# Output staging tile and its store semaphore: from one per batch to one shared by all chunks

A Trainium2 kernel in raw Bass, reviewed for correctness before it was run.

## The reference

~~~python
import numpy as np
import jax
import jax.numpy as jnp
def _softmax(x, axis=-1):
    return jax.nn.softmax(x, axis=axis)
def _gelu(x):
    return jax.nn.gelu(x, approximate=True)
def _silu(x):
    return jax.nn.silu(x)
def _sigmoid(x):
    return jax.nn.sigmoid(x)
def _layernorm(x, axis=-1, eps=1e-05):
    m = jnp.mean(x, axis=axis, keepdims=True)
    v = jnp.var(x, axis=axis, keepdims=True)
    return (x - m) / jnp.sqrt(v + eps)
def _scatter_add(tgt, idx, src, axis=0):
    return tgt.at[idx].add(src)
def _segment_sum(src, seg, n):
    return jax.ops.segment_sum(src, seg, n)
kernel_name = 'mk_seq_postln_d1_jaxref_r4_80e6c5'
def setup_inputs(seed: int=0):
    np.random.seed(seed)
    _w = jnp.asarray
    def _L0_attn_setup():
        import jax, jax.numpy as jnp
        import numpy as np
        N_EMBD = 256
        N_HEAD = 16
        HEAD_SIZE = N_EMBD // N_HEAD
        B, T = (8, 1024)
        EPS = 0.001
        key = jax.random.key(seed)
        k1, k2, k3 = jax.random.split(key, 3)
        x = jax.random.normal(k1, (B, T, N_EMBD), dtype=jnp.float32)
        Wqkv = jax.random.normal(k2, (3 * N_EMBD, N_EMBD), dtype=jnp.float32) * 0.02
        bqkv = jnp.zeros((3 * N_EMBD,), dtype=jnp.float32)
        Wproj = jax.random.normal(k3, (N_EMBD, N_EMBD), dtype=jnp.float32) * 0.02
        bproj = jnp.zeros((N_EMBD,), dtype=jnp.float32)
        scale = jnp.asarray(1.0 / np.sqrt(HEAD_SIZE), dtype=jnp.float32)
        return {'x': x, 'Wqkv': Wqkv, 'bqkv': bqkv, 'Wproj': Wproj, 'bproj': bproj, 'scale': scale}
    _L0_attn_in = _L0_attn_setup()
    def _L0_ffn_setup():
        import jax, jax.numpy as jnp
        import numpy as np
        B, S, N_EMBD = (4, 1024, 256)
        HIDDEN = 4 * N_EMBD
        M_BITS_FC = 3
        M_BITS_PROJ = 3
        BLOCK_K = 32
        def block_quant(v, m_bits, bk):
            *lead, K = v.shape
            vb = v.reshape(*lead, K // bk, bk)
            amax = jnp.max(jnp.abs(vb), axis=-1, keepdims=True)
            tiny = jnp.asarray(2.0 ** (-126), v.dtype)
            e = jnp.floor(jnp.log2(jnp.maximum(amax, tiny)))
            scale = jnp.exp2(e - m_bits)
            q = jnp.round(vb / scale) * scale
            q = vb + jax.lax.stop_gradient(q - vb)
            return q.reshape(v.shape)
        def lowprec_linear(x, w, b, m_bits, bk):
            xq = block_quant(x, m_bits, bk)
            wq = block_quant(w, m_bits, bk)
            return jnp.einsum('bsk,nk->bsn', xq, wq) + b
        key = jax.random.key(seed)
        k0, k1, k2 = jax.random.split(key, 3)
        x = jax.random.normal(k0, (B, S, N_EMBD), jnp.float32)
        w_fc = jax.random.normal(k1, (HIDDEN, N_EMBD), jnp.float32) * (1.0 / np.sqrt(N_EMBD))
        b_fc = jnp.zeros((HIDDEN,), jnp.float32)
        w_proj = jax.random.normal(k2, (N_EMBD, HIDDEN), jnp.float32) * (1.0 / np.sqrt(HIDDEN))
        b_proj = jnp.zeros((N_EMBD,), jnp.float32)
        return {'x': x, 'w_fc': w_fc, 'b_fc': b_fc, 'w_proj': w_proj, 'b_proj': b_proj}
    _L0_ffn_in = _L0_ffn_setup()
    _d = {'L0_attn_x': _L0_attn_in['x'], 'L0_attn_Wqkv': _L0_attn_in['Wqkv'], 'L0_attn_bqkv': _L0_attn_in['bqkv'], 'L0_attn_Wproj': _L0_attn_in['Wproj'], 'L0_attn_bproj': _L0_attn_in['bproj'], 'L0_attn_scale': _L0_attn_in['scale'], 'L0_ffn_w_fc': _L0_ffn_in['w_fc'], 'L0_ffn_b_fc': _L0_ffn_in['b_fc'], 'L0_ffn_w_proj': _L0_ffn_in['w_proj'], 'L0_ffn_b_proj': _L0_ffn_in['b_proj']}
    _x0 = _d['L0_attn_x']
    _d['L0_attn_x'] = jax.random.normal(jax.random.fold_in(jax.random.key(seed), 1), (2, 2048, 256), dtype=_x0.dtype)
    del _x0
    return _d
def reference(L0_attn_x, L0_attn_Wqkv, L0_attn_bqkv, L0_attn_Wproj, L0_attn_bproj, L0_attn_scale, L0_ffn_w_fc, L0_ffn_b_fc, L0_ffn_w_proj, L0_ffn_b_proj):
    def _L0_attn_ref(x, Wqkv, bqkv, Wproj, bproj, scale):
        import jax, jax.numpy as jnp
        import numpy as np
        N_EMBD = 256
        N_HEAD = 16
        HEAD_SIZE = N_EMBD // N_HEAD
        B, T = (8, 1024)
        EPS = 0.001
        Bsz, Tlen, C = x.shape
        H, D = (N_HEAD, HEAD_SIZE)
        qkv = jnp.einsum('btc,ec->bte', x, Wqkv) + bqkv
        q, k, v = jnp.split(qkv, 3, axis=-1)
        q = q.reshape(Bsz, Tlen, H, D) * scale
        k = k.reshape(Bsz, Tlen, H, D) * scale
        v = v.reshape(Bsz, Tlen, H, D)
        q = jax.nn.elu(q) + 1.0
        k = jax.nn.elu(k) + 1.0
        kv = k * v
        k_cumsum = jnp.cumsum(k, axis=1)
        kv_cumsum = jnp.cumsum(kv, axis=1)
        denom = jnp.einsum('bthd,bthd->bth', q, k_cumsum)
        denom = jnp.clip(denom, EPS, None)[..., None]
        y = q * kv_cumsum / denom
        y = y.reshape(Bsz, Tlen, C)
        return jnp.einsum('btc,ec->bte', y, Wproj) + bproj
    def _L0_ffn_ref(x, w_fc, b_fc, w_proj, b_proj):
        import jax, jax.numpy as jnp
        import numpy as np
        B, S, N_EMBD = (4, 1024, 256)
        HIDDEN = 4 * N_EMBD
        M_BITS_FC = 3
        M_BITS_PROJ = 3
        BLOCK_K = 32
        def block_quant(v, m_bits, bk):
            *lead, K = v.shape
            vb = v.reshape(*lead, K // bk, bk)
            amax = jnp.max(jnp.abs(vb), axis=-1, keepdims=True)
            tiny = jnp.asarray(2.0 ** (-126), v.dtype)
            e = jnp.floor(jnp.log2(jnp.maximum(amax, tiny)))
            scale = jnp.exp2(e - m_bits)
            q = jnp.round(vb / scale) * scale
            q = vb + jax.lax.stop_gradient(q - vb)
            return q.reshape(v.shape)
        def lowprec_linear(x, w, b, m_bits, bk):
            xq = block_quant(x, m_bits, bk)
            wq = block_quant(w, m_bits, bk)
            return jnp.einsum('bsk,nk->bsn', xq, wq) + b
        h = lowprec_linear(x, w_fc, b_fc, M_BITS_FC, BLOCK_K)
        h = jax.nn.gelu(h, approximate=False)
        return lowprec_linear(h, w_proj, b_proj, M_BITS_PROJ, BLOCK_K)
    x = L0_attn_x
    x = _layernorm(x + _L0_attn_ref(x, L0_attn_Wqkv, L0_attn_bqkv, L0_attn_Wproj, L0_attn_bproj, L0_attn_scale), axis=-1)
    x = _layernorm(x + _L0_ffn_ref(x, L0_ffn_w_fc, L0_ffn_b_fc, L0_ffn_w_proj, L0_ffn_b_proj), axis=-1)
    return x
_drawn_inputs = setup_inputs
def setup_inputs(seed=0):
    import zlib
    import numpy as np
    out = dict(_drawn_inputs(seed))
    spreads = {'L0_attn_bqkv': (0.0, 0.1),
     'L0_attn_bproj': (0.0, 0.1),
     'L0_ffn_b_fc': (0.0, 0.1),
     'L0_ffn_b_proj': (0.0, 0.1)}
    factors = {'L0_attn_Wqkv': 4.485}
    for name, (base, spread) in spreads.items():
        noise = np.random.default_rng([zlib.crc32(name.encode()), seed]).standard_normal(out[name].shape)
        drawn = base * np.exp(spread * noise) if base else spread * noise
        out[name] = jnp.asarray(drawn.astype(out[name].dtype))
    for name, factor in factors.items():
        out[name] = (out[name] * factor).astype(out[name].dtype)
    return out
~~~

## The kernel before

This version passed the check below.

~~~python
from contextlib import ExitStack
import concourse.bass as bass
from concourse import mybir
F32 = mybir.dt.float32
BF16 = mybir.dt.bfloat16
U32 = mybir.dt.uint32
ALU = mybir.AluOpType
ACT = mybir.ActivationFunctionType
AX_X = mybir.AxisListType.X
P = 128
HEADS = 16
LN_EPS = 1e-5
DEN_EPS = 1e-3
BLOCK_K = 32
MANTISSA = 3
EXPONENT_BITS = 0x7F800000
TINY = 2.0 ** -126
ROUNDER = 1.5 * 2.0 ** (23 - MANTISSA)
def wait(engine, sem, value):
    if isinstance(value, int) and value <= 0:
        return
    engine.wait_ge(sem, value)
def block_kernel(nc, x, Wqkv, bqkv, Wproj, bproj, scale, w_fc, b_fc, w_pr, b_pr, out):
    BATCH, T, C = x.shape
    HID = w_fc.shape[0]
    CC = C // P
    TILES = 4
    TOK = TILES * P
    ROUNDS = T // TOK
    CHUNKS = BATCH * ROUNDS
    E = 3 * C // P
    HC = HID // P
    HALF = HID // 2
    HD = C // HEADS
    HPC = P // HD
    XB = C // BLOCK_K
    HB = HID // BLOCK_K
    assert BATCH == 2 and CC == 2 and E == 6 and HALF == 512 and TOK == 512
    BIAS_LOADS = 5
    x_d = x.rearrange("b (r t p) c -> b r p t c", t=TILES, p=P)
    out_d = out.rearrange("b (r t p) c -> b r p t c", t=TILES, p=P)
    with ExitStack() as ctx:
        def sb(name, shape, dt=F32):
            return ctx.enter_context(nc.sbuf_tensor(name, shape, dt))
        def bank(name):
            return ctx.enter_context(nc.psum_tensor(name, [P, 512], F32))
        def sem(name):
            return ctx.enter_context(nc.semaphore(name))
        ident = sb("ident", [P, P])
        ident16 = sb("ident16", [P, P], BF16)
        headmask = sb("headmask", [P, CC, HEADS])
        ones3 = sb("ones3", [3, P], BF16)
        minus_half = sb("minus_half", [P, TILES])
        Wqkv_sb = sb("Wqkv_sb", [P, E, C])
        WqkvT = sb("WqkvT", [P, CC, 3 * C])
        Wproj_sb = sb("Wproj_sb", [P, CC, C])
        WprojT = sb("WprojT", [P, CC, C])
        w_fc_sb = sb("w_fc_sb", [P, HC, C])
        w_fcT = sb("w_fcT", [P, CC, HID], BF16)
        w_pr_sb = sb("w_pr_sb", [P, CC, HID])
        w_prT = sb("w_prT", [P, HC, C], BF16)
        w_round = sb("w_round", [P, HC * C])
        w_q = sb("w_q", [P, HC * C], BF16)
        w_amax = sb("w_amax", [P, HC * XB])
        bqkv_sb = sb("bqkv_sb", [P, E])
        zbias = sb("zbias", [P, 4])
        zbias1 = sb("zbias1", [P, 4])
        scale_sb = sb("scale_sb", [P, 1])
        bproj_sb = sb("bproj_sb", [P, C])
        b_pr_sb = sb("b_pr_sb", [P, C])
        b_fc3 = sb("b_fc3", [3, HID])
        b_rest = sb("b_rest", [3, HID])
        b_part = sb("b_part", [3, 3, HID], BF16)
        b_rows = sb("b_rows", [3, HID], BF16)
        x_sb = sb("x_sb", [P, 2, TILES, C])
        xb = sb("xb", [P, TILES, C])
        xT = sb("xT", [P, CC, TOK])
        expz = sb("expz", [P, 4, TOK])
        qf = sb("qf", [P, CC, TOK])
        kf = sb("kf", [P, CC, TOK])
        kv = sb("kv", [P, CC, TOK])
        ksum = sb("ksum", [P, BATCH, CC, TOK])
        kvsum = sb("kvsum", [P, BATCH, CC, TOK])
        qk = sb("qk", [P, CC, TOK])
        num = sb("num", [P, CC, TOK])
        y = sb("y", [P, CC, TOK])
        ones_row = sb("ones_row", [P, TOK])
        den = sb("den", [P, TILES * HEADS])
        rec = sb("rec", [P, TILES, HEADS])
        rec_wide = sb("rec_wide", [P, TILES, C])
        r1 = sb("r1", [P, TILES, C])
        stats1 = sb("stats1", [P, TILES, 6])
        mv1 = sb("mv1", [P, 4, TILES])
        mean1 = sb("mean1", [P, TILES])
        vareps1 = sb("vareps1", [P, TILES])
        rstd1 = sb("rstd1", [P, TILES])
        x1 = sb("x1", [P, TILES, C])
        xb2 = sb("xb2", [P, TILES, C])
        x_amax = sb("x_amax", [P, TILES * XB])
        x_round = sb("x_round", [P, TILES * C])
        xq = sb("xq", [P, TILES, C], BF16)
        xqT = sb("xqT", [P, CC, TOK], BF16)
        h = sb("h", [P, 2, HID])
        h_amax = sb("h_amax", [P, 2, HB])
        h_round = sb("h_round", [P, 2, HID])
        hq = sb("hq", [P, 2, HID], BF16)
        hT = sb("hT", [P, 2, HC, P], BF16)
        r2 = sb("r2", [P, TILES, C])
        stats2 = sb("stats2", [P, TILES, 6])
        mv2 = sb("mv2", [P, 4, TILES])
        mean2 = sb("mean2", [P, TILES])
        vareps2 = sb("vareps2", [P, TILES])
        rstd2 = sb("rstd2", [P, TILES])
        o_sb = sb("o_sb", [P, 2, TILES, C])
        ring = [bank(f"ring{i}") for i in range(4)]
        hbank = [bank(f"hbank{i}") for i in range(2)]
        tbank = bank("tbank")
        misc = bank("misc")
        t16 = tbank[:, :].bitcast(BF16)
        down_ps = misc[:, 0:C]
        den_ps = misc[:, C:C + TILES * HEADS]
        s_x = [sem(f"x_loaded{b}") for b in range(2)]
        s_wqkv, s_wproj, s_wfc, s_wpr = sem("wqkv_loaded"), sem("wproj_loaded"), sem("wfc_loaded"), sem("wpr_loaded")
        s_bias = sem("bias_loaded")
        s_out = [sem(f"out_stored{b}") for b in range(2)]
        s_id = sem("ident_ready")
        s_half = sem("minus_half_ready")
        s_zero = sem("zeros_ready")
        s_zb = sem("zbias_ready")
        s_wT_ps = sem("weights_transposed")
        s_wT = sem("weightsT_ready")
        s_w_amax, s_w_exp, s_w_magic, s_w_round, s_wq = sem("w_amax_done"), sem("w_exponent_done"), sem("w_rounder_ready"), sem("w_rounded"), sem("w_quantised")
        s_w16_ps, s_w16 = sem("wq_transposed"), sem("wqT_ready")
        s_brow = sem("bias_rows")
        s_masks = sem("masks_ready")
        s_xT_ps = sem("xT_in_psum")
        s_xT = sem("xT_ready")
        s_qkv = sem("qkv_in_psum")
        s_z = sem("z_activated")
        s_f = sem("feature_ready")
        s_kv = sem("kv_ready")
        s_scan = sem("scan_done")
        s_qk = sem("qk_ready")
        s_num = sem("num_ready")
        s_den_ps = sem("den_in_psum")
        s_den = sem("den_clipped")
        s_rec = sem("rec_ready")
        s_recw = sem("rec_wide_ready")
        s_recb = sem("rec_broadcast")
        s_y = sem("y_ready")
        s_proj = sem("proj_in_psum")
        s_xb = sem("xb_ready")
        s_r1 = sem("residual1_ready")
        s_st1 = sem("stats1_ready")
        s_mv1 = sem("mean_var1_ready")
        s_ve1 = sem("vareps1_ready")
        s_rs1 = sem("rstd1_ready")
        s_x1 = sem("x1_ready")
        s_xamax, s_xexp, s_xmagic = sem("x_amax_done"), sem("x_exponent_done"), sem("x_rounder_ready")
        s_xround = sem("x_rounded")
        s_xb2 = sem("xb2_ready")
        s_xq = sem("xq_ready")
        s_xqT_ps, s_xqT = sem("xqT_in_psum"), sem("xqT_ready")
        s_h_ps = sem("h_in_psum")
        s_h = sem("h_ready")
        s_hamax, s_hexp, s_hmagic = sem("h_amax_done"), sem("h_exponent_done"), sem("h_rounder_ready")
        s_hround = sem("h_rounded")
        s_hq = sem("hq_ready")
        s_hT_ps, s_hT = sem("hT_in_psum"), sem("hT_ready")
        s_down = sem("down_in_psum")
        s_r2 = sem("residual2_ready")
        s_st2 = sem("stats2_ready")
        s_mv2 = sem("mean_var2_ready")
        s_ve2 = sem("vareps2_ready")
        s_rs2 = sem("rstd2_ready")
        s_o = sem("out_ready")
        block = ctx.enter_context(nc.Block())
        def run(engine, step):
            step((0, 0, 0), None)
            step((1, 1, 0), (0, 0, 0))
            with engine.Fori(0, ROUNDS - 1) as i:
                step((2 * i + 2, 0, i + 1), (2 * i + 1, 1, i))
                step((2 * i + 3, 1, i + 1), (2 * i + 2, 0, i + 1))
            step(None, (CHUNKS - 1, 1, ROUNDS - 1))
        @block.sync
        def _(sp):
            sp.dma_start(Wqkv_sb[:, :, :], Wqkv.rearrange("(e p) c -> p e c", p=P)).then_inc(s_wqkv, 16)
            sp.dma_start(x_sb[:, 0], x_d[0, 0]).then_inc(s_x[0], 16)
            sp.dma_start(x_sb[:, 1], x_d[1, 0]).then_inc(s_x[1], 16)
            sp.dma_start(w_pr_sb[:, :, :], w_pr.rearrange("(e p) c -> p e c", p=P)).then_inc(s_wpr, 16)
            def load(S, b, R):
                wait(sp, s_xT_ps, 2 * (S - 1))
                wait(sp, s_xb, S - 1)
                sp.dma_start(x_sb[:, b], x_d[b, bass.ds(R, 1)].rearrange("o p t c -> (o p) t c")).then_inc(s_x[b], 16)
            def store(S, b, R):
                wait(sp, s_o, S + 1)
                sp.dma_start(out_d[b, bass.ds(R, 1)].rearrange("o p t c -> (o p) t c"), o_sb[:, b]).then_inc(s_out[b], 16)
            with sp.Fori(0, ROUNDS - 1) as i:
                load(2 * i + 2, 0, i + 1)
                load(2 * i + 3, 1, i + 1)
                store(2 * i, 0, i)
                store(2 * i + 1, 1, i)
            store(CHUNKS - 2, 0, ROUNDS - 1)
            store(CHUNKS - 1, 1, ROUNDS - 1)
            for b in range(2):
                sp.wait_ge(s_out[b], 16 * ROUNDS)
        @block.gpsimd
        def _(pool):
            nc.gpsimd.memset(ident[:, :], 0.0).then_inc(s_id, 1)
            pool.wait_ge(s_id, 1)
            nc.gpsimd.affine_select(out=ident[:, :], in_=ident[:, :], compare_op=ALU.not_equal, fill=1.0, base=0,
                                    pattern=[[-1, P]], channel_multiplier=1).then_inc(s_id, 1)
            nc.gpsimd.memset(minus_half[:, :], -0.5).then_inc(s_half, 1)
            pool.wait_ge(s_half, 1)
            def add_bias(S, b, R):
                wait(pool, s_bias, BIAS_LOADS * 16)
                wait(pool, s_x[b], 16 * (R + 1))
                wait(pool, s_r1, 2 * S)
                nc.gpsimd.tensor_tensor(xb[:, :, :], x_sb[:, b], bproj_sb[:, :].unsqueeze(1).broadcast_to([P, TILES, C]),
                                        ALU.add).then_inc(s_xb, 1)
            def products(S, b, c):
                wait(pool, s_f, 4 * S + 2 * c + 2)
                wait(pool, s_scan, 4 * S + 2 * c + 2)
                nc.gpsimd.tensor_tensor(qk[:, c], qf[:, c], ksum[:, b, c], ALU.mult).then_inc(s_qk, 1)
                nc.gpsimd.tensor_tensor(num[:, c], qf[:, c], kvsum[:, b, c], ALU.mult).then_inc(s_num, 1)
            def rstd_1(S):
                wait(pool, s_ve1, S + 1)
                nc.gpsimd.tensor_tensor(rstd1[:, :], vareps1[:, :], minus_half[:, :], ALU.pow).then_inc(s_rs1, 1)
            def round_x(S):
                wait(pool, s_xmagic, S + 1)
                nc.gpsimd.tensor_tensor(x_round[:, :].rearrange("p (g j) -> p g j", j=BLOCK_K),
                                        x1[:, :, :].rearrange("p t (g j) -> p (t g) j", j=BLOCK_K),
                                        x_amax[:, :].unsqueeze(2).broadcast_to([P, TILES * XB, BLOCK_K]),
                                        ALU.add).then_inc(s_xround, 1)
                wait(pool, s_r2, 4 * S)
                nc.gpsimd.tensor_tensor(xb2[:, :, :], x1[:, :, :], b_pr_sb[:, :].unsqueeze(1).broadcast_to([P, TILES, C]),
                                        ALU.add).then_inc(s_xb2, 1)
            def round_h(S, t):
                wait(pool, s_hmagic, 4 * S + t + 1)
                wait(pool, s_hq, 4 * S + t - 1)
                nc.gpsimd.tensor_tensor(h_round[:, t % 2].rearrange("p (g j) -> p g j", j=BLOCK_K),
                                        h[:, t % 2].rearrange("p (g j) -> p g j", j=BLOCK_K),
                                        h_amax[:, t % 2].unsqueeze(2).broadcast_to([P, HB, BLOCK_K]),
                                        ALU.add).then_inc(s_hround, 1)
            def rstd_2(S):
                wait(pool, s_ve2, S + 1)
                nc.gpsimd.tensor_tensor(rstd2[:, :], vareps2[:, :], minus_half[:, :], ALU.pow).then_inc(s_rs2, 1)
            def round_w(n, w):
                wait(pool, s_w_magic, n + 1)
                nc.gpsimd.tensor_tensor(w_round[:, :].rearrange("p (g j) -> p g j", j=BLOCK_K), w,
                                        w_amax[:, :].unsqueeze(2).broadcast_to([P, HC * XB, BLOCK_K]),
                                        ALU.add).then_inc(s_w_round, 1)
            def step(att, ffn):
                if ffn:
                    round_x(ffn[0])
                if att:
                    add_bias(*att)
                    products(att[0], att[1], 0)
                    products(att[0], att[1], 1)
                    if ffn is None:
                        round_w(0, w_fc_sb[:, :, :].rearrange("p e (g j) -> p (e g) j", j=BLOCK_K))
                        round_w(1, w_pr_sb[:, :, :].rearrange("p e (g j) -> p (e g) j", j=BLOCK_K))
                if ffn:
                    for t in range(TILES):
                        round_h(ffn[0], t)
                if att:
                    rstd_1(att[0])
                if ffn:
                    rstd_2(ffn[0])
            run(pool, step)
        @block.scalar
        def _(act):
            act.dma_start(scale_sb[:, :], scale.rearrange("(o c) -> o c", o=1).broadcast_to([P, 1])).then_inc(s_bias, 16)
            with nc.allow_non_contiguous_dma(reason="768 biases, once"):
                act.dma_start(bqkv_sb[:, :], bqkv.rearrange("(e p) -> p e", p=P)).then_inc(s_bias, 16)
            act.dma_start(Wproj_sb[:, :, :], Wproj.rearrange("(e p) c -> p e c", p=P)).then_inc(s_wproj, 16)
            act.dma_start(w_fc_sb[:, :, :], w_fc.rearrange("(e p) c -> p e c", p=P)).then_inc(s_wfc, 16)
            act.dma_start(b_fc3[:, :], b_fc.rearrange("(o c) -> o c", o=1).broadcast_to([3, HID])).then_inc(s_bias, 16)
            act.dma_start(bproj_sb[:, :], bproj.rearrange("(o c) -> o c", o=1).broadcast_to([P, C])).then_inc(s_bias, 16)
            act.dma_start(b_pr_sb[:, :], b_pr.rearrange("(o c) -> o c", o=1).broadcast_to([P, C])).then_inc(s_bias, 16)
            act.wait_ge(s_bias, BIAS_LOADS * 16)
            for c in range(CC):
                act.wait_ge(s_wT_ps, c + 1)
                nc.scalar.activation(WqkvT[:, c, 0:2 * C], ring[c][:, :], ACT.Copy, scale=scale_sb[:, 0:1]).then_inc(s_wT, 1)
            act.wait_ge(s_wT_ps, 3)
            nc.scalar.copy(WqkvT[:, :, 2 * C:3 * C], ring[2][:, :].rearrange("p (c n) -> p c n", c=CC)).then_inc(s_wT, 1)
            def copy_xT(S):
                for c in range(CC):
                    wait(act, s_xT_ps, 2 * S + c + 1)
                    nc.scalar.copy(xT[:, c], ring[c][:, :]).then_inc(s_xT, 1)
            def activate(S, n):
                c, is_k = n // 2, n % 2 == 0
                row = (2 if is_k else 0) + c
                ps = ring[(2, 0, 1, 3)[n]]
                wait(act, s_qkv, 6 * S + (1, 3, 4, 6)[n])
                wait(act, s_f, 4 * (S - 1) + n + 1)
                nc.scalar.activation(expz[:, n], ps[:, :], ACT.Exp, bias=zbias[:, row:row + 1])
                nc.scalar.activation((kf if is_k else qf)[:, c], ps[:, :], ACT.Identity,
                                     bias=zbias1[:, row:row + 1]).then_inc(s_z, 1)
            def gelu(S, t):
                for half in range(2):
                    wait(act, s_h_ps, 8 * S + 2 * t + half + 1)
                    wait(act, s_hround, 4 * S + t - 1)
                    nc.scalar.activation(h[:, t % 2, half * HALF:(half + 1) * HALF], hbank[half][:, :],
                                         ACT.Gelu).then_inc(s_h, 1)
            def copy_xqT(S):
                wait(act, s_xqT_ps, S + 1)
                nc.scalar.copy(xqT[:, :, :].rearrange("p c n -> p (c n)").bitcast(U32), tbank[:, :].bitcast(U32)).then_inc(s_xqT, 1)
            def copy_hT(S, t):
                wait(act, s_hT_ps, 4 * S + t + 1)
                wait(act, s_down, 4 * S + t - 1)
                nc.scalar.copy(hT[:, t % 2].rearrange("p c n -> p (c n)").bitcast(U32), tbank[:, :].bitcast(U32)).then_inc(s_hT, 1)
            def step(att, ffn):
                if att:
                    copy_xT(att[0])
                    if ffn is None:
                        act.wait_ge(s_zb, 2)
                    for n in range(4):
                        activate(att[0], n)
                    if ffn is None:
                        act.wait_ge(s_wT_ps, 4)
                        nc.scalar.copy(WprojT[:, :, :], tbank[:, :].rearrange("p (c n) -> p c n", c=CC)).then_inc(s_wT, 1)
                        for half in range(2):
                            act.wait_ge(s_w16_ps, half + 1)
                            nc.scalar.copy(w_fcT[:, half].bitcast(U32), hbank[half][:, :].bitcast(U32)).then_inc(s_w16, 1)
                        for half in range(2):
                            act.wait_ge(s_w16_ps, half + 3)
                            nc.scalar.copy(w_prT[:, half * 4:half * 4 + 4].rearrange("p c n -> p (c n)").bitcast(U32),
                                           hbank[half][:, :].bitcast(U32)).then_inc(s_w16, 1)
                if ffn:
                    S = ffn[0]
                    copy_xqT(S)
                    gelu(S, 0)
                    gelu(S, 1)
                    copy_hT(S, 0)
                    gelu(S, 2)
                    copy_hT(S, 1)
                    gelu(S, 3)
                    copy_hT(S, 2)
                    copy_hT(S, 3)
            run(act, step)
        @block.vector
        def _(dve):
            nc.vector.memset(ones_row[:, :], 1.0)
            nc.vector.memset(ksum[:, :, :, TOK - 1:TOK], 0.0)
            nc.vector.memset(kvsum[:, :, :, TOK - 1:TOK], 0.0)
            nc.vector.memset(headmask[:, :, :], 0.0).then_inc(s_zero, 1)
            nc.vector.memset(ones3[:, :], 1.0).then_inc(s_masks, 1)
            dve.wait_ge(s_id, 2)
            dve.wait_ge(s_zero, 1)
            nc.vector.tensor_copy(ident16[:, :], ident[:, :]).then_inc(s_masks, 1)
            for c in range(CC):
                nc.vector.reduce_sum(headmask[:, c, HPC * c:HPC * (c + 1)],
                                     ident[:, :].rearrange("p (h d) -> p h d", d=HD), AX_X).then_inc(s_masks, 1)
            dve.wait_ge(s_bias, BIAS_LOADS * 16)
            nc.vector.tensor_scalar(zbias[:, :], bqkv_sb[:, 0:4], scale_sb[:, 0:1], None, ALU.mult).then_inc(s_zb, 1)
            dve.wait_ge(s_zb, 1)
            nc.vector.tensor_scalar(zbias1[:, :], zbias[:, :], 1.0, None, ALU.add).then_inc(s_zb, 1)
            def bias_rows():
                src = b_fc3
                for r in range(3):
                    nc.vector.tensor_copy(b_part[:, r], src[:, :]).then_inc(s_brow, 1)
                    dve.wait_ge(s_brow, 3 * r + 1)
                    if r < 2:
                        nc.vector.tensor_tensor(b_rest[:, :], src[:, :], b_part[:, r], ALU.subtract).then_inc(s_brow, 1)
                    if r == 0:
                        nc.vector.tensor_scalar(b_rows[:, :], b_part[:, r], ident[0:3, r:r + 1], None, ALU.mult).then_inc(s_brow, 1)
                    else:
                        nc.vector.scalar_tensor_tensor(b_rows[:, :], b_part[:, r], ident[0:3, r:r + 1], b_rows[:, :],
                                                       ALU.mult, ALU.add).then_inc(s_brow, 1)
                    dve.wait_ge(s_brow, 3 * r + 3 if r < 2 else 8)
                    src = b_rest
            def rounder(amax, s_amax, s_exp, s_magic, n):
                wait(dve, s_amax, n)
                nc.vector.tensor_scalar(amax.bitcast(U32), amax.bitcast(U32), EXPONENT_BITS, None,
                                        ALU.bitwise_and).then_inc(s_exp, 1)
                wait(dve, s_exp, n)
                nc.vector.tensor_scalar(amax, amax, TINY, ROUNDER, ALU.max, ALU.mult).then_inc(s_magic, 1)
            def quantise_w(n, w, w_sem):
                dve.wait_ge(w_sem, 16)
                nc.vector.tensor_reduce(w_amax[:, :], w, AX_X, ALU.max, apply_absolute_value=True).then_inc(s_w_amax, 1)
                rounder(w_amax[:, :], s_w_amax, s_w_exp, s_w_magic, n + 1)
                dve.wait_ge(s_w_round, n + 1)
                if n:
                    dve.wait_ge(s_w16_ps, 2)
                nc.vector.tensor_tensor(w_q[:, :].rearrange("p (g j) -> p g j", j=BLOCK_K),
                                        w_round[:, :].rearrange("p (g j) -> p g j", j=BLOCK_K),
                                        w_amax[:, :].unsqueeze(2).broadcast_to([P, HC * XB, BLOCK_K]),
                                        ALU.subtract).then_inc(s_wq, 1)
            def feature(S, n):
                c = n // 2
                dst = (kf if n % 2 == 0 else qf)[:, c]
                wait(dve, s_z, 4 * S + n + 1)
                nc.vector.scalar_tensor_tensor(dst, expz[:, n], 1.0, dst, ALU.min, ALU.max).then_inc(s_f, 1)
            def sums(S, b, c):
                wait(dve, s_qkv, 6 * S + 3 * c + 2)
                wait(dve, s_f, 4 * S + 2 * c + 1)
                nc.vector.scalar_tensor_tensor(kv[:, c], ring[(3, 2)[c]][:, :], bqkv_sb[:, 4 + c:5 + c], kf[:, c],
                                               ALU.add, ALU.mult).then_inc(s_kv, 1)
                nc.vector.tensor_tensor_scan(ksum[:, b, c], ones_row[:, :], kf[:, c], ksum[:, b, c, TOK - 1:TOK],
                                             ALU.mult, ALU.add).then_inc(s_scan, 1)
                wait(dve, s_kv, 2 * S + c + 1)
                nc.vector.tensor_tensor_scan(kvsum[:, b, c], ones_row[:, :], kv[:, c], kvsum[:, b, c, TOK - 1:TOK],
                                             ALU.mult, ALU.add).then_inc(s_scan, 1)
            def denominator(S):
                wait(dve, s_den_ps, S + 1)
                nc.vector.tensor_scalar(den[:, :], den_ps, DEN_EPS, None, ALU.max).then_inc(s_den, 1)
                wait(dve, s_den, S + 1)
                nc.vector.reciprocal(rec[:, :, :].rearrange("p t h -> p (t h)"), den[:, :]).then_inc(s_rec, 1)
                wait(dve, s_rec, S + 1)
                nc.vector.tensor_copy(rec_wide[:, :, :].rearrange("p t (h d) -> p (t h) d", d=HD),
                                      rec[:, :, :].rearrange("p t h -> p (t h)").unsqueeze(2).broadcast_to([P, TILES * HEADS, HD])).then_inc(s_recw, 1)
            def attention_out(S):
                for c in range(CC):
                    wait(dve, s_recb, 2 * S + c + 1)
                    wait(dve, s_num, 2 * S + c + 1)
                    nc.vector.tensor_tensor(y[:, c], num[:, c], ring[c][:, :], ALU.mult).then_inc(s_y, 1)
            def residual_1(S):
                wait(dve, s_xb, S + 1)
                for g in range(2):
                    wait(dve, s_proj, 2 * S + g + 1)
                    nc.vector.tensor_tensor(r1[:, 2 * g:2 * g + 2].rearrange("p t c -> p (t c)"), ring[2 + g][:, :],
                                            xb[:, 2 * g:2 * g + 2].rearrange("p t c -> p (t c)"), ALU.add).then_inc(s_r1, 1)
            def mean_var(S, r, stats, mv, mean, vareps, s_r, n_r, s_st, s_mv, s_ve):
                wait(dve, s_r, n_r)
                for t in range(TILES):
                    last = nc.vector.bn_stats(stats[:, t], r[:, t])
                last.then_inc(s_st, 1)
                wait(dve, s_st, S + 1)
                mean_e, m2_e, mean_o, m2_o = (stats[:, :, n] for n in (1, 2, 4, 5))
                nc.vector.tensor_tensor(mv[:, 0], mean_e, mean_o, ALU.add)
                nc.vector.tensor_tensor(mv[:, 1], mean_e, mean_o, ALU.subtract)
                nc.vector.scalar_tensor_tensor(mv[:, 2], m2_e, C * LN_EPS, m2_o, ALU.add, ALU.add).then_inc(s_mv, 1)
                wait(dve, s_mv, 2 * S + 1)
                nc.vector.tensor_scalar(mean[:, :], mv[:, 0], 0.5, None, ALU.mult)
                nc.vector.scalar_tensor_tensor(mv[:, 3], mv[:, 1], 0.25, mv[:, 1], ALU.mult, ALU.mult).then_inc(s_mv, 1)
                wait(dve, s_mv, 2 * S + 2)
                nc.vector.scalar_tensor_tensor(vareps[:, :], mv[:, 2], 1.0 / C, mv[:, 3], ALU.mult, ALU.add).then_inc(s_ve, 1)
            def normalise(dst, r, mean, rstd, s_done):
                for t in range(TILES):
                    last = nc.vector.tensor_scalar(dst[:, t], r[:, t], mean[:, t:t + 1], rstd[:, t:t + 1],
                                                   ALU.subtract, ALU.mult)
                last.then_inc(s_done, 1)
            def norm_1(S):
                wait(dve, s_rs1, S + 1)
                wait(dve, s_xb2, S)
                normalise(x1, r1, mean1, rstd1, s_x1)
                wait(dve, s_x1, S + 1)
                nc.vector.tensor_reduce(x_amax[:, :], x1[:, :, :].rearrange("p t (g j) -> p (t g) j", j=BLOCK_K), AX_X,
                                        ALU.max, apply_absolute_value=True).then_inc(s_xamax, 1)
                rounder(x_amax[:, :], s_xamax, s_xexp, s_xmagic, S + 1)
            def quantise_x(S):
                wait(dve, s_xround, S + 1)
                nc.vector.tensor_tensor(xq[:, :, :].rearrange("p t (g j) -> p (t g) j", j=BLOCK_K),
                                        x_round[:, :].rearrange("p (g j) -> p g j", j=BLOCK_K),
                                        x_amax[:, :].unsqueeze(2).broadcast_to([P, TILES * XB, BLOCK_K]),
                                        ALU.subtract).then_inc(s_xq, 1)
            def h_exponents(S, t):
                wait(dve, s_h, 8 * S + 2 * t + 2)
                nc.vector.tensor_reduce(h_amax[:, t % 2], h[:, t % 2].rearrange("p (g j) -> p g j", j=BLOCK_K), AX_X,
                                        ALU.max, apply_absolute_value=True).then_inc(s_hamax, 1)
                rounder(h_amax[:, t % 2], s_hamax, s_hexp, s_hmagic, 4 * S + t + 1)
            def quantise_h(S, t):
                wait(dve, s_hround, 4 * S + t + 1)
                wait(dve, s_hT_ps, 4 * S + t - 1)
                nc.vector.tensor_tensor(hq[:, t % 2].rearrange("p (g j) -> p g j", j=BLOCK_K),
                                        h_round[:, t % 2].rearrange("p (g j) -> p g j", j=BLOCK_K),
                                        h_amax[:, t % 2].unsqueeze(2).broadcast_to([P, HB, BLOCK_K]),
                                        ALU.subtract).then_inc(s_hq, 1)
            def residual_2(S, t):
                wait(dve, s_down, 4 * S + t + 1)
                wait(dve, s_xb2, S + 1)
                nc.vector.tensor_tensor(r2[:, t], down_ps, xb2[:, t], ALU.add).then_inc(s_r2, 1)
            def norm_2(S, b, R):
                wait(dve, s_rs2, S + 1)
                wait(dve, s_out[b], 16 * R)
                normalise(o_sb[:, b], r2, mean2, rstd2, s_o)
            def step(att, ffn):
                if att:
                    S, b, _ = att
                    feature(S, 0)
                if ffn:
                    norm_1(ffn[0])
                if att:
                    sums(S, b, 0)
                    feature(S, 1)
                if ffn:
                    quantise_x(ffn[0])
                if att:
                    feature(S, 2)
                    sums(S, b, 1)
                    feature(S, 3)
                    if ffn is None:
                        quantise_w(0, w_fc_sb[:, :, :].rearrange("p e (g j) -> p (e g) j", j=BLOCK_K), s_wfc)
                        bias_rows()
                        quantise_w(1, w_pr_sb[:, :, :].rearrange("p e (g j) -> p (e g) j", j=BLOCK_K), s_wpr)
                if ffn:
                    F = ffn[0]
                    h_exponents(F, 0)
                    h_exponents(F, 1)
                    quantise_h(F, 0)
                if att:
                    denominator(S)
                if ffn:
                    h_exponents(F, 2)
                    quantise_h(F, 1)
                    residual_2(F, 0)
                if att:
                    attention_out(S)
                if ffn:
                    h_exponents(F, 3)
                    quantise_h(F, 2)
                    residual_2(F, 1)
                if att:
                    residual_1(S)
                if ffn:
                    quantise_h(F, 3)
                    residual_2(F, 2)
                if att:
                    mean_var(S, r1, stats1, mv1, mean1, vareps1, s_r1, 2 * S + 2, s_st1, s_mv1, s_ve1)
                if ffn:
                    residual_2(F, 3)
                    mean_var(F, r2, stats2, mv2, mean2, vareps2, s_r2, 4 * F + 4, s_st2, s_mv2, s_ve2)
                    norm_2(*ffn)
            run(dve, step)
        @block.tensor
        def _(pe):
            pe.wait_ge(s_id, 2)
            pe.wait_ge(s_wqkv, 16)
            for c in range(CC):
                for e in range(4):
                    last = nc.tensor.transpose(ring[c][:, e * P:(e + 1) * P], Wqkv_sb[:, e, c * P:(c + 1) * P], ident[:, :])
                last.then_inc(s_wT_ps, 1)
            for c in range(CC):
                for e in range(2):
                    last = nc.tensor.transpose(ring[2][:, c * C + e * P:c * C + (e + 1) * P],
                                               Wqkv_sb[:, 4 + e, c * P:(c + 1) * P], ident[:, :])
            last.then_inc(s_wT_ps, 1)
            def transpose_x(S, b, R):
                wait(pe, s_x[b], 16 * (R + 1))
                for c in range(CC):
                    if isinstance(S, int) and S == 0:
                        pe.wait_ge(s_wT, c + 1)
                    wait(pe, s_y, 2 * (S - 1) + c + 1)
                    for t in range(TILES):
                        last = nc.tensor.transpose(ring[c][:, t * P:(t + 1) * P], x_sb[:, b, t, c * P:(c + 1) * P], ident[:, :])
                    last.then_inc(s_xT_ps, 1)
            def project_qkv(S):
                wait(pe, s_xT, 2 * S + 2)
                uses = [(2, 2, s_r1, 2 * (S - 1) + 1), (4, 3, s_r1, 2 * (S - 1) + 2), (0, 0, None, 0),
                        (3, 1, None, 0), (5, 2, s_z, 4 * S + 1), (1, 3, s_kv, 2 * S + 1)]
                for e, n, freed, count in uses:
                    if freed is not None:
                        wait(pe, freed, count)
                    for c in range(CC):
                        last = nc.tensor.matmul(ring[n][:, :], WqkvT[:, c, e * P:(e + 1) * P], xT[:, c], start=(c == 0), stop=(c == CC - 1))
                    last.then_inc(s_qkv, 1)
            def denominators(S, F):
                wait(pe, s_qk, 2 * S + 2)
                wait(pe, s_r2, 4 * F)
                for t in range(TILES):
                    for c in range(CC):
                        last = nc.tensor.matmul(den_ps[:, t * HEADS:(t + 1) * HEADS], qk[:, c, t * P:(t + 1) * P], headmask[:, c],
                                                start=(c == 0), stop=(c == CC - 1))
                last.then_inc(s_den_ps, 1)
            def broadcast_rec(S):
                wait(pe, s_recw, S + 1)
                for c in range(CC):
                    wait(pe, s_z, 4 * S + 2 + c)
                    for t in range(TILES):
                        last = nc.tensor.transpose(ring[c][:, t * P:(t + 1) * P],
                                                   rec_wide[:, t, c * P:(c + 1) * P], ident[:, :])
                    last.then_inc(s_recb, 1)
            def project_out(S):
                wait(pe, s_y, 2 * S + 2)
                for g in range(2):
                    wait(pe, (s_kv, s_z)[g], (2 * S + 2, 4 * S + 4)[g])
                    for t in (2 * g, 2 * g + 1):
                        for c in range(CC):
                            last = nc.tensor.matmul(ring[2 + g][:, (t % 2) * C:(t % 2 + 1) * C], y[:, c, t * P:(t + 1) * P],
                                                    WprojT[:, c], start=(c == 0), stop=(c == CC - 1))
                    last.then_inc(s_proj, 1)
            def transpose_xq(S):
                wait(pe, s_xq, S + 1)
                wait(pe, s_hT, 4 * S)
                for c in range(CC):
                    for t in range(TILES):
                        last = nc.tensor.transpose(t16[:, c * TOK + t * P:c * TOK + (t + 1) * P], xq[:, t, c * P:(c + 1) * P], ident16[:, :])
                last.then_inc(s_xqT_ps, 1)
            def up(S, t):
                if t == 0:
                    wait(pe, s_xqT, S + 1)
                for half in range(2):
                    wait(pe, s_h, 8 * S + 2 * t + half - 1)
                    cols = slice(half * HALF, (half + 1) * HALF)
                    nc.tensor.matmul(hbank[half][:, :], ones3[:, :], b_rows[:, cols], start=True, stop=False)
                    for c in range(CC):
                        last = nc.tensor.matmul(hbank[half][:, :], xqT[:, c, t * P:(t + 1) * P], w_fcT[:, c, cols],
                                                start=False, stop=(c == CC - 1))
                    last.then_inc(s_h_ps, 1)
            def transpose_hq(S, t):
                wait(pe, s_hq, 4 * S + t + 1)
                wait(pe, s_hT, 4 * S + t)
                for c in range(HC):
                    last = nc.tensor.transpose(t16[:, c * P:(c + 1) * P], hq[:, t % 2, c * P:(c + 1) * P], ident16[:, :])
                last.then_inc(s_hT_ps, 1)
            def down(S, t, chunks_of_den):
                wait(pe, s_hT, 4 * S + t + 1)
                wait(pe, s_r2, 4 * S + t)
                if t == 0:
                    wait(pe, s_den, chunks_of_den)
                for c in range(HC):
                    last = nc.tensor.matmul(down_ps, hT[:, t % 2, c], w_prT[:, c], start=(c == 0), stop=(c == HC - 1))
                last.then_inc(s_down, 1)
            def prepare_ffn_weights():
                pe.wait_ge(s_wq, 1)
                for c in range(CC):
                    ps = hbank[c][:, :].bitcast(BF16)
                    for e in range(HC):
                        last = nc.tensor.transpose(ps[:, e * P:(e + 1) * P], w_q[:, e * C + c * P:e * C + (c + 1) * P], ident16[:, :])
                    last.then_inc(s_w16_ps, 1)
                pe.wait_ge(s_wq, 2)
                for half in range(2):
                    pe.wait_ge(s_w16, half + 1)
                    ps = hbank[half][:, :].bitcast(BF16)
                    for n in range(4):
                        for e in range(CC):
                            hc = half * 4 + n
                            last = nc.tensor.transpose(ps[:, n * C + e * P:n * C + (e + 1) * P], w_q[:, e * HID + hc * P:e * HID + (hc + 1) * P], ident16[:, :])
                    last.then_inc(s_w16_ps, 1)
            def step(att, ffn):
                if att:
                    S = att[0]
                    transpose_x(*att)
                    if ffn is None:
                        pe.wait_ge(s_wT, 3)
                    project_qkv(S)
                    if ffn is None:
                        pe.wait_ge(s_wproj, 16)
                        for c in range(CC):
                            for e in range(CC):
                                last = nc.tensor.transpose(tbank[:, c * C + e * P:c * C + (e + 1) * P], Wproj_sb[:, e, c * P:(c + 1) * P], ident[:, :])
                        last.then_inc(s_wT_ps, 1)
                        pe.wait_ge(s_masks, 4)
                        prepare_ffn_weights()
                        pe.wait_ge(s_wT, 4)
                if ffn:
                    F = ffn[0]
                    transpose_xq(F)
                    up(F, 0)
                    up(F, 1)
                    transpose_hq(F, 0)
                    up(F, 2)
                if att:
                    denominators(S, ffn[0] if ffn else 0)
                if ffn:
                    down(F, 0, att[0] + 1 if att else CHUNKS)
                    transpose_hq(F, 1)
                    up(F, 3)
                if att:
                    broadcast_rec(S)
                if ffn:
                    down(F, 1, 0)
                    transpose_hq(F, 2)
                if att:
                    project_out(S)
                if ffn:
                    down(F, 2, 0)
                    transpose_hq(F, 3)
                    down(F, 3, 0)
                if att and not ffn:
                    pe.wait_ge(s_w16, 4)
                    pe.wait_ge(s_brow, 8)
            run(pe, step)
_INS = ['L0_attn_x', 'L0_attn_Wqkv', 'L0_attn_bqkv', 'L0_attn_Wproj', 'L0_attn_bproj', 'L0_attn_scale',
        'L0_ffn_w_fc', 'L0_ffn_b_fc', 'L0_ffn_w_proj', 'L0_ffn_b_proj']
def kernel(**inputs):
    import numpy as _np
    import concourse.bacc as _bacc
    from concourse import mybir as _mybir
    from concourse.bass_utils import run_bass_kernel_spmd as _run
    nc = _bacc.Bacc("TRN2", target_bir_lowering=False, num_devices=1)
    arrays, args = {}, []
    for name in _INS:
        a = _np.ascontiguousarray(inputs[name])
        if a.ndim == 0:
            a = a.reshape(1)
        arrays[f"in_{name}_dram"] = a
        args.append(nc.dram_tensor(f"in_{name}_dram", a.shape, _mybir.dt.from_np(a.dtype), kind="ExternalInput").ap())
    shape = inputs['L0_attn_x'].shape
    args.append(nc.dram_tensor("out_dram", shape, _mybir.dt.float32, kind="ExternalOutput").ap())
    block_kernel(nc, *args)
    r = _run(nc, [arrays], core_ids=[0])
    return r.results[0]["out_dram"]
~~~

## The change

The normalised output of each 512-token chunk is staged in SBUF before SP stores it. The new version keeps a single `o_sb` tile of `[P, TILES, C]` instead of one per batch, and counts all stores on one semaphore, `s_out`. `norm_2` of chunk S waits until all S earlier stores have landed before it overwrites the tile. This frees 4 KiB per partition and one semaphore, and the previous store has nearly a whole step in which to finish.

~~~diff
--- before.py
+++ after.py
@@ -110,9 +110,9 @@
         mv2 = sb("mv2", [P, 4, TILES])
         mean2 = sb("mean2", [P, TILES])
         vareps2 = sb("vareps2", [P, TILES])
         rstd2 = sb("rstd2", [P, TILES])
-        o_sb = sb("o_sb", [P, 2, TILES, C])
+        o_sb = sb("o_sb", [P, TILES, C])
         ring = [bank(f"ring{i}") for i in range(4)]
         hbank = [bank(f"hbank{i}") for i in range(2)]
         tbank = bank("tbank")
         misc = bank("misc")
@@ -121,9 +121,9 @@
         den_ps = misc[:, C:C + TILES * HEADS]
         s_x = [sem(f"x_loaded{b}") for b in range(2)]
         s_wqkv, s_wproj, s_wfc, s_wpr = sem("wqkv_loaded"), sem("wproj_loaded"), sem("wfc_loaded"), sem("wpr_loaded")
         s_bias = sem("bias_loaded")
-        s_out = [sem(f"out_stored{b}") for b in range(2)]
+        s_out = sem("out_stored")
         s_id = sem("ident_ready")
         s_half = sem("minus_half_ready")
         s_zero = sem("zeros_ready")
         s_zb = sem("zbias_ready")
@@ -193,18 +193,17 @@
                 wait(sp, s_xb, S - 1)
                 sp.dma_start(x_sb[:, b], x_d[b, bass.ds(R, 1)].rearrange("o p t c -> (o p) t c")).then_inc(s_x[b], 16)
             def store(S, b, R):
                 wait(sp, s_o, S + 1)
-                sp.dma_start(out_d[b, bass.ds(R, 1)].rearrange("o p t c -> (o p) t c"), o_sb[:, b]).then_inc(s_out[b], 16)
+                sp.dma_start(out_d[b, bass.ds(R, 1)].rearrange("o p t c -> (o p) t c"), o_sb[:, :, :]).then_inc(s_out, 16)
             with sp.Fori(0, ROUNDS - 1) as i:
                 load(2 * i + 2, 0, i + 1)
                 load(2 * i + 3, 1, i + 1)
                 store(2 * i, 0, i)
                 store(2 * i + 1, 1, i)
             store(CHUNKS - 2, 0, ROUNDS - 1)
             store(CHUNKS - 1, 1, ROUNDS - 1)
-            for b in range(2):
-                sp.wait_ge(s_out[b], 16 * ROUNDS)
+            sp.wait_ge(s_out, 16 * CHUNKS)
         @block.gpsimd
         def _(pool):
             nc.gpsimd.memset(ident[:, :], 0.0).then_inc(s_id, 1)
             pool.wait_ge(s_id, 1)
@@ -470,12 +469,12 @@
             def residual_2(S, t):
                 wait(dve, s_down, 4 * S + t + 1)
                 wait(dve, s_xb2, S + 1)
                 nc.vector.tensor_tensor(r2[:, t], down_ps, xb2[:, t], ALU.add).then_inc(s_r2, 1)
-            def norm_2(S, b, R):
+            def norm_2(S):
                 wait(dve, s_rs2, S + 1)
-                wait(dve, s_out[b], 16 * R)
-                normalise(o_sb[:, b], r2, mean2, rstd2, s_o)
+                wait(dve, s_out, 16 * S)
+                normalise(o_sb, r2, mean2, rstd2, s_o)
             def step(att, ffn):
                 if att:
                     S, b, _ = att
                     feature(S, 0)
@@ -520,9 +519,9 @@
                     mean_var(S, r1, stats1, mv1, mean1, vareps1, s_r1, 2 * S + 2, s_st1, s_mv1, s_ve1)
                 if ffn:
                     residual_2(F, 3)
                     mean_var(F, r2, stats2, mv2, mean2, vareps2, s_r2, 4 * F + 4, s_st2, s_mv2, s_ve2)
-                    norm_2(*ffn)
+                    norm_2(F)
             run(dve, step)
         @block.tensor
         def _(pe):
             pe.wait_ge(s_id, 2)
~~~

## The check

The check is the build for the chip, then a run in the instruction-level simulator with its race detector on. The run must end, and the outputs must be finite and agree with the reference within bounds. The ways it can end:

A. it passes
B. a data race: two accesses to the same memory (SBUF, PSUM or DRAM) that nothing orders, a PSUM bank conflict among them
C. a semaphore race: a wait that different increments can meet, or an increment or clear that is not ordered with a wait and can change what the wait sees
D. deadlock or hang: instructions wait on each other for ever, whether the build finds the cycle, the simulator stops, or the run times out
E. NaN or inf turns up in an output or on the way
F. wrong values: finite, but they differ from the reference by more than the check allows
G. a read of memory that was never written or still holds another tile's data, or an access out of bounds
H. the build refuses the kernel: no space, an operand or instruction that the hardware rules do not allow, or a check of the builder such as low-precision accumulation
I. the chip stops the program with an error

## The review, before the run

Sizes: T = 2048 and TOK = 512, so ROUNDS = 4 and CHUNKS = 8. `Fori(0, ROUNDS - 1)` makes three trips.

**`o_sb` reuse.** DVE writes it in `normalise(o_sb, r2, mean2, rstd2, s_o)` and SP's DMA reads it.
- Write before read: `wait(sp, s_o, S + 1)` follows the increment on the fourth `tensor_scalar`. `s_o` rises once per chunk, and this hand-off is unchanged.
- Read before overwrite: `wait(dve, s_out, 16 * S)` demands S complete stores. Chunk 0 skips the wait, with nothing in flight. In the loop F is 2i+1 then 2i+2, so the waits are 16, 32, 48, 64, 80, 96. The last step waits for 112, which is stores 0 to 6. Each wait covers exactly the store of chunk S-1, which is the previous user of the single tile. The old count `16 * R` would have been too small here, and it was replaced.

**Can different stores' increments meet one `s_out` wait?** The Trainium skill's page "DMA: Bandwidth & Descriptors" warns that two DMAs in flight on one semaphore can fill a count before the first has landed. The danger would be stores 2i and 2i+1, which stand back to back on SP.
- Store S is issued only after `s_o >= S+1`, which requires `norm_2(S)` to have finished.
- `norm_2(S)` itself passed `s_out >= 16*S`, so store S-1 had fully landed.
- The chain DMA S-1, DVE wait, normalise, `s_o`, SP wait, DMA S allows one store in flight. Every increment is ordered.

**End of kernel.** `sp.wait_ge(s_out, 16 * CHUNKS)` is 128. Eight stores of 16 give 128: six in the loop and two after it.

**Deadlock.** This place deserves the least trust, because the wait is one chunk tighter and SP is in order. SP's trip i is load(2i+2), load(2i+3), store(2i), store(2i+1).
- `norm_2(2i+1)`, in the step with attention chunk 2i+2, now needs store(2i), which sits behind load(2i+3). That load waits for `s_xT_ps >= 4i+4` and `s_xb >= 2i+2`. Those are the transposes and `add_bias` of chunk 2i+1, both in the preceding step. Neither depends on `norm_2(2i+1)`.
- Store(2i) also needs `norm_2(2i)`, at the end of the preceding DVE step.
- `norm_2(2i+2)` needs store(2i+1), which waits only for `norm_2(2i+1)`. Its own attention chunk 2i+3 was loaded earlier in the same trip.
- Worked at i = 2: load(7) needs chunk 5's transposes and bias add, from step (5, 4). Then store(4) frees `norm_2(5)`, store(5) frees `norm_2(6)`, and after the loop store(6) frees `norm_2(7)`.
- No cycle exists. DVE may at worst stall for a store's latency.

**Shapes and names.** `dst[:, t]` on `[P, TILES, C]` gives `[P, C]`, as it does for `x1`. The DMA source `o_sb[:, :, :]` is `[P, TILES, C]`, matching `"o p t c -> (o p) t c"`. `norm_2(F)` matches the new signature. No `s_out[b]` or `o_sb[:, b]` remains. `b` in the DVE step is still used by `sums`. The final step with `att` None passes `F` only.

**Output addressing.** `out_d[b, bass.ds(R, 1)]` is unchanged, so the DRAM destinations are disjoint.

**Uninitialised reads.** All four tiles of `o_sb` are written before each store.

**Space.** `o_sb` is the last SBUF allocation and shrinks, so nothing else moves. There is one semaphore fewer.

**PSUM and numerics.** No bank, matmul flag or arithmetic changed, and the earlier version passed.

**Register waits.** `16 * S` with S = 2i+1 is affine, like the existing `8 * S + ...` waits.

Chances: A 95%, B 1%, C 1.5%, D 1%, E 0.2%, F 0.5%, G 0.2%, H 0.5%, I 0.1%.

Forecast: A

## The result

The version passed the check.

## Which parts matter

Each of these was run through the same check:

- the change without its part at lines 197 to 197 (from `sp.dma_start(out_d[b, bass.ds(R, 1)].rearrange("o p t c -> (o p) t c")`) of the kernel before: was refused by the build ("AssertionError: in_.size() = 32768, out.size() = 131072 in_.shape = (128, 256), out.shape = (128, 4, 256) /   line 691, in kernel: block_kernel(nc, *args) /   line 185, in block_kernel: @block.sync")

## Why

The whole change rests on one chain that allows a single store in flight.

**The single tile.** `o_sb` is written by `normalise(o_sb, r2, mean2, rstd2, s_o)` on DVE and read by SP's store.
- Before writing, `norm_2(S)` runs `wait(dve, s_out, 16 * S)`, so stores 0 to S-1 have landed.
- Before reading, SP runs `wait(sp, s_o, S + 1)`, so chunk S has been normalised.
- The two waits alternate: normalise S, store S, normalise S+1. Over eight chunks the DVE waits are 0 (skipped), 16, 32, and so on to 112.

The small slip here would be to keep the old count `16 * R`. For chunk 1, R is the loop variable at 0, so the wait would be met at once and DVE could overwrite the tile while store 0 was still reading it (not run).

**The shared semaphore.** The Trainium skill's DMA page says that early completions of one DMA can fill a count meant for another when both are in flight on one semaphore. That cannot happen here. Store S needs `s_o >= S + 1`, which needs `norm_2(S)`, which needs all S earlier stores complete.

A wait of `16 * (S - 1)`, as two tiles on one semaphore would invite, would allow two stores in flight and break this (not run).

**The final wait.** `sp.wait_ge(s_out, 16 * CHUNKS)` asks for 128, and eight stores of 16 make exactly 128. A larger target would never be met (not run).

**No cycle on SP.** SP's trip is in order: load(2i+2), load(2i+3), store(2i), store(2i+1).
- `norm_2(2i+1)` stands at the end of the DVE step with attention chunk 2i+2, and it now needs store(2i).
- Store(2i) stands behind load(2i+3) on SP. That load waits for `s_xT_ps` at 4i+4 and `s_xb` at 2i+2, both given by chunk 2i+1's attention in the preceding step.
- Neither count depends on the stalled `norm_2`, so SP reaches store(2i) and DVE is released.

If a trip put its stores before its loads, it would close a cycle (not run). Store(2i+1) waits for `norm_2(2i+1)`. On DVE that call comes after `feature` of chunk 2i+2 in the same step, and that `feature` depends on load(2i+2), which would then stand behind the store.

**Shapes.** The tile lost its batch dimension, so every use had to lose its index. The one part left out shows this for the store line. With the old store line kept, `o_sb[:, b]` selects one `[128, 256]` slice of the new tile, and the build refuses it: `in_.size() = 32768, out.size() = 131072`. With `o_sb[:, :, :]` both sides are `(128, 4, 256)`. That old line would also have indexed `s_out`, but the refusal shown is the size check.

**What is not settled.** The pass shows that this order ends and is free of detected races. No run loosened the DVE wait or changed the final count, so the consequences given for those slips are reasoned from the code. Nothing shown measures how long DVE stalls on the previous store.

## On a chip

The simulator pass does not show a chip run or its timing. The Trainium skill's page "DMA: Bandwidth & Descriptors" supports the store wait on hardware, since the full 16 means the data has landed and only one store is in flight on `s_out`. That `s_o`, attached only to the last of four `tensor_scalar` writes, also covers the first three rests on the code's ordering as before the change; no chip run is shown.

## The review in hindsight

The forecast was right. The deciding step was "The chain DMA S-1, DVE wait, normalise, `s_o`, SP wait, DMA S allows one store in flight. Every increment is ordered." It closed the buffer reuse and the shared semaphore together, using both waits and not the DVE count alone.

The second useful step was the deadlock check. It named the two counts that load(2i+3) waits for and placed their producers in the preceding step, which clears the new dependency of `norm_2(2i+1)` on store(2i).

The line on shapes, "The DMA source `o_sb[:, :, :]` is `[P, TILES, C]`", is the only claim that a separate run tested. With the old index kept, the build refused the kernel over sizes of 32768 and 131072. No real flaw was found in the review.

## What to carry to other kernels

When a double buffer becomes a single one, recount the reuse wait in terms of the chunk number, because the old per-buffer count is too small. When several DMAs then share one semaphore, show from the waits on both sides that no DMA which a wait does not count can be in flight beside those it counts (here at most one store is in flight), since mixed completions can meet a count early. Change every index of the shrunken tile: a leftover index can still slice and select something else, and here the DMA's size check caught it.
